# A change to a kernel

A Trainium2 kernel in raw Bass. Each change is traced through the code before it is run; then its result is given, and at the end why.

## The kernel

This version passes the check below. Parts that the changes do not touch are left out, as marked.

~~~python
from contextlib import ExitStack
import numpy as np
import concourse.bass as bass
from concourse import mybir
F32 = mybir.dt.float32
F32R = mybir.dt.float32r
BF16 = mybir.dt.bfloat16
U32 = mybir.dt.uint32
ALU = mybir.AluOpType
ACT = mybir.ActivationFunctionType
AX = mybir.AxisListType
P = 128
# ... lines 13 to 18 stand in the diff
    def __init__(self, nc, start, end):
        self.nc, self.at, self.end = nc, start, end
    def place(self, name, shape, dt=F32):
        size = int(np.prod(shape[1:])) * (2 if dt == BF16 else 4)
        offset = self.at
        self.at += (size + 31) // 32 * 32
        assert self.at <= self.end, (name, self.at, self.end)
        return self.nc.alloc_sbuf_tensor_at(name, shape, dt, offset=offset)
def three(a_hi, a_lo, b_hi, b_lo):
    return [(a_hi, b_hi), (a_hi, b_lo), (a_lo, b_hi)]
def build(nc, x, x_t, w_qkv, w_out, decay_param, gate_t, w_gu, w_down, sg_t, su_t, sd_t, out):
    T, D = x.shape
    E, _, _, GU = w_gu.shape
    I = GU // 2
    SI = sg_t.shape[1]
    BT = 512
    NB = T // BT
    NJ = BT // P
    NT = T // P
    KC = D // P
    SC = SI // P
    IH = I // 2
    SLOTS = E * CAP
    HW = D // HEADS
# ... lines 43 to 63 stand in the diff
    shift = [both.place(f"shift{i}", [P, 1]) for i in range(4)]
    wgu_at = [both.at + 4 * i * KC * GU for i in range(2)]
    wgu_buf = [both.place(f"wgu{i}", [P, KC, GU]) for i in range(2)]
    wdn_buf = [both.place(f"wdn{i}", [IH, 2, D]) for i in range(2)]
    att = Map(nc, both.at, end)
# ... lines 69 to 85 left out
    before = att.place("before", [P, P], BF16)
    not_before = att.place("not_before", [P, P], BF16)
    ones = att.place("ones", [P, P], BF16)
    head_sum = att.place("head_sum", [P, KC, HEADS])
    head_send = att.place("head_send", [HEADS, KC, P], F32R)
    expert_no = att.place("expert_no", [P, E], BF16)
    decay = att.place("decay", [P, KC])
    xres = [att.place(f"xres{i}", [P, D]) for i in range(2)]
    state = att.place("state", [P, KC, 2])
    num = [att.place(f"num{i}", [P, BT]) for i in range(KC + 2)]
    att_hi = att.place("att_hi", [P, KC, BT], F32R)
    att_lo = att.place("att_lo", [P, KC, BT], F32R)
# ... lines 98 to 120 stand in the diff
    hi_at, lo_at = both.at, both.at + KC * chunk
    xs_at = lo_at + KC * chunk
    x_at = xs_at + 2 * BT * 4
    over_lo = Map(nc, lo_at, xs_at)
# ... lines 125 to 128 left out
    over_hi = Map(nc, hi_at, lo_at)
# ... lines 130 to 138 left out
    sd_lo = Map(nc, x_at + 3 * half, x_at + 4 * half).place("sd_lo", [P, SC, D], F32R)
    shared_stage = Map(nc, both.at - 2 * 4 * (KC * GU + 2 * D), both.at)
    sg_stage = shared_stage.place("sg_stage", [P, KC, SI])
    su_stage = shared_stage.place("su_stage", [P, KC, SI])
    sd_stage = shared_stage.place("sd_stage", [P, SC, D])
    late = Map(nc, projected_end, kept_from)
    shared_rows = [late.place(f"shared_rows{b}", [P, NJ, D]) for b in range(EARLY_FIRST)]
    late_weights_at = late.at
    wgu_at += [late.at + 4 * i * KC * GU for i in range(NG - 2)]
# ... lines 148 to 159 stand in the diff
    hid_et = [late.place(f"hid_et{i}", [IH, 2, P]) for i in range(2)]
# ... lines 161 to 166 stand in the diff
    fin_sb = [fin_map.place(f"fin{i}", [P, NJ, D]) for i in range(2)]
    fin_map = Map(nc, late_weights_at, fin_end)
    fin_sb += [fin_map.place(f"fin{i}", [P, NJ, D]) for i in range(2, NB)]
    FINS = len(fin_sb)
    NE, NEO = E, len(eo)
# ... lines 172 to 190 left out
    def tile_of(it, c):
        i = it * KC + c - 2 * KC
        return i if 0 <= i < NT else None
# ... lines 194 to 223 left out
    block_order, fin_order, fins_after = [], [], []
# ... lines 225 to 234 left out
    fin_slot = {b: n for n, b in enumerate(block_order)}
    assert FINS == NB
    NFIN = len(fin_order)
# ... lines 238 to 240 left out
    eo_slot = [e % NEO for e in range(NE)]
    rows_take = {}
    with ExitStack() as ctx:
        def sem(name):
            return ctx.enter_context(nc.semaphore(name))
        def sems(name, n):
            return [sem(f"{name}{i}") for i in range(n)]
        banks = [ctx.enter_context(nc.psum_tensor(f"bank{i}", [P, 512], F32)) for i in range(8)]
        proj_ps, turn_ps, rows_ps, small_ps, send_ps, count_ps = banks[0:3], banks[3], banks[4], banks[5], banks[6], banks[7]
        xg_ps, gu_ps, ht_ps, eo_ps = banks[3], banks[4:6], banks[6], banks[7]
# ... lines 251 to 266 stand in the diff
            sem("xgt_hi_done"), sem("wgu_hi_done"), sem("tanh_e_done"), sem("hid_et_done"), sem("eo_done"))
        stage_lo, x_lo_first, decay_done = sem("stage_lo"), sem("x_lo_first"), sem("decay_done")
        phi_k_done, run_k_done, kv_done, run_kv_done = sem("phi_k_done"), sem("run_k_done"), sem("kv_done"), sem("run_kv_done")
        phi_q_done, qk_done, den_clipped, rden_done, rden_lo_done = (
# ... lines 271 to 279 stand in the diff
        k_mm, v_mm, q_mm, heads_mm, rden_mm, send_mm, out_mm = (
            sem("k_mm"), sem("v_mm"), sem("q_mm"), sem("heads_mm"), sem("rden_mm"), sem("send_mm"), sem("out_mm"))
# ... lines 282 to 288 stand in the diff
        for b in range(NB):
            for c in range(SC):
                freed += [(silu_done, SC * b + c + 1), (hid_s_done, SC * b + c + 1)]
            for j in range(NJ):
                rows_take[b, j] = len(freed)
                freed.append((rows_copied, NJ * b + j + 1) if b < EARLY else (fin_added, fin_no[b, j] + 1))
        def unit_take(b):
            return 3 * STEPS + b * (2 * SC + NJ)
        def x1_slot(i):
            return (NSTAGE + i) % NJ
        block = ctx.enter_context(nc.Block())
        @block.sync
        def _(sp):
            def stage_load(m):
                kind, c, n = stage_items[m]
# ... lines 304 to 346 left out
            def clear_sums(b):
                dst = acc_dram[1][b * BT:(b + 1) * BT, :].rearrange("(p r) (n w) -> p (r n) w", p=P, w=P)
                sp.dma_start(dst, zeros[:, :].unsqueeze(1).to_broadcast([P, BT * D // P // P, P])).then_inc(zeroed, 16)
# ... lines 350 to 355 left out
            def mix(it, c, at):
                tile = out_at(it, c, at)
# ... lines 358 to 364 stand in the diff
                fills = fills_at(it, c)
# ... lines 366 to 374 left out
                if tile is not None:
                    sp.wait_ge(x1t_done, tile + 1)
                    sp.dma_start(x1t_dram[tile // NJ, :, :, tile % NJ * P:(tile % NJ + 1) * P], x1t_sb[tile % 2][:, :, :]).then_inc(x1t_out[tile % 2], 16)
                for at in (0, 2):
                    before_step = (it, c - 1) if c else (it - 1, KC - 1)
                    stored = out_at(*before_step, at)
# ... lines 381 to 387 stand in the diff
                    stage_more(STAGED_FROM[c, 2])
# ... lines 389 to 394 stand in the diff
            sp.dma_start(decay[:, :], decay_param).then_inc(decay_in, 16)
# ... lines 396 to 400 left out
            load_x(1, 0)
# ... lines 402 to 408 stand in the diff
                    if (it, c) == (1, 0):
# ... lines 410 to 412 left out
                        sp.wait_ge(consts, C_ZEROS)
# ... lines 414 to 425 left out
            for lane in range(2):
                sp.wait_ge(x1t_out[lane], 16 * NT // 2)
            for lane in range(NJ):
# ... lines 429 to 439 stand in the diff
                load_down(e)
# ... lines 441 to 444 left out
            for e in range(NE):
                if e + NG < NE:
                    load_gate_up(e + NG)
                if e and e - 1 + ND < NE:
                    load_down(e - 1 + ND)
                for _ in range(fills_of[e]):
                    unit()
            def finish_load(b):
                slot = fin_slot[b]
                sp.wait_ge(rows_added[0], 16 * NE // 2)
                sp.wait_ge(rows_added[1], 16 * (NE // 2 - 1))
                sp.wait_ge(eo_mm, NE)
                src = acc_dram[0][b * BT:(b + 1) * BT, :].rearrange("(j p) d -> p j d", p=P)
                sp.dma_start(fin_sb[slot][:, :, :], src).then_inc(fin_in[slot], 16)
            finished = [0]
            def finish_norm():
                n = finished[0]
                finished[0] += 1
                b, j = fin_order[n]
# ... lines 464 to 470 stand in the diff
                if added[0] - finished[0] > BEHIND:
                    finish_norm()
            for i in range(UNITS_LEFT):
# ... lines 474 to 477 left out
                if i == 0:
                    for b in block_order:
                        finish_load(b)
                for _ in fins_after[i]:
# ... lines 482 to 490 stand in the diff
                kind, c, n = stage_items[m]
                act.wait_ge(stage_in[m % NJ], 16 * (m // NJ + 1))
                if kind == "qkv":
                    act.copy(wqkv_hi[:, 3 * c + n, :, :], x1_sb[m % NJ][:, :].rearrange("p (k n) -> p k n", k=KC)).then_inc(stage_hi, 1)
                elif kind == "x":
                    act.copy(x_hi[0][:, c, :], x1_sb[m % NJ][:, :]).then_inc(stage_hi, 1)
                else:
                    act.copy(wout_hi[:, c, :], x1_sb[m % NJ][:, :]).then_inc(stage_hi, 1)
# ... lines 499 to 546 left out
            def unit():
# ... lines 548 to 567 left out
                for j in (2 * pair, 2 * pair + 1) if b < EARLY else ():
# ... lines 569 to 573 left out
                    if b == 3 and j == 0:
                        act.wait_ge(rest_mm, NT)
                        act.wait_ge(out_mm, NT)
                        act.wait_ge(slot_done, NT)
                    act.copy(shared_rows[b][:, j, :], proj_ps[rows_take[b, j] % 3][:, :]).then_inc(rows_copied, 1)
            def step(it, c):
                working, tile, before_tile = it < NB, tile_of(it, c), tile_of(it, c - 1)
# ... lines 581 to 589 stand in the diff
                if working:
# ... lines 591 to 626 left out
                if c == 0 and 0 <= it - 1 < NB:
                    b = it - 1
                    act.wait_ge(rden_mm, b + 1)
                    if b:
# ... lines 631 to 640 stand in the diff
                split_x(0, k)
# ... lines 642 to 644 left out
            act.activation(decay[:, :], decay[:, :], ACT.Exp, scale=-1.0).then_inc(exp_decay, 1)
# ... lines 646 to 657 left out
            def split_rows(e):
                act.wait_ge(xgt_mm, e + 1)
                if e >= 2:
                    act.wait_ge(gu_mm, e - 1)
                act.copy(xgt_hi[e % 2][:, :, :], xg_ps[:, :].rearrange("p (k s) -> p k s", k=KC)).then_inc(xgt_hi_done, 1)
            def split_expert(e):
                act.wait_ge(gu_in[e % NG], 16 * (e // NG + 1))
                if e >= 2:
                    act.wait_ge(gu_mm, e - 1)
                act.copy(wgu_hi[e % 2][:, :, :], wgu_buf[e % NG][:, :, :]).then_inc(wgu_hi_done, 1)
            def scale_rows(e):
# ... lines 669 to 675 stand in the diff
            act.wait_ge(scattered, 16 * TOP_K * NT)
            for lane in range(2):
                act.wait_ge(x1t_out[lane], 16 * NT // 2)
            for lane in range(NJ):
                act.wait_ge(x1_out[lane], 16 * NT // NJ)
                act.wait_ge(acc_out[lane], 16 * NT // NJ)
            for _ in range(BEFORE_EXPERTS[0]):
                unit()
            act.wait_ge(table_in, 16)
# ... lines 685 to 729 left out
        def _(dve):
            def stage_split(m):
                kind, c, n = stage_items[m]
# ... lines 733 to 815 left out
            def unit():
                b, part = divmod(unit_at[0], UNITS)
                unit_at[0] += 1
                if part < 2 * SC:
# ... lines 820 to 828 left out
                    else:
# ... lines 830 to 834 left out
                        dve.scalar_tensor_tensor(out=hid_s[:, :], in0=silu_s[:, :], scalar=0.5, in1=ps[:, :],
                                                 op0=ALU.mult, op1=ALU.mult).then_inc(hid_s_done, 1)
# ... lines 837 to 842 left out
            def step(it, c):
                working, tile, before_tile = it < NB, tile_of(it, c), tile_of(it, c - 1)
                s = it * KC + c
# ... lines 846 to 872 stand in the diff
                    if s:
                        dve.wait_ge(run_kv_done, s)
                    dve.scalar_tensor_tensor(out=phi_k[:, :], in0=e_sb[0][:, :], scalar=1.0, in1=relu_sb[:, :],
                                             op0=ALU.min, op1=ALU.add).then_inc(phi_k_done, 1)
# ... lines 877 to 888 left out
                if working:
# ... lines 890 to 895 left out
                    dve.tensor_tensor_scan(out=run_k[:, :], data0=dec, data1=phi_k[:, :], initial=state[:, c, 0:1],
                                           op0=ALU.mult, op1=ALU.add).then_inc(run_k_done, 1)
# ... lines 898 to 910 stand in the diff
                    dve.wait_ge(phi_k_done, s + 1)
                    if s:
                        dve.wait_ge(run_kv_done, s)
                    else:
                        dve.wait_ge(consts, C_SEND)
                    dve.tensor_tensor(kv[:, :], phi_k[:, :], proj_ps[1][:, :], ALU.mult).then_inc(kv_done, 1)
# ... lines 917 to 941 left out
                if c == 0 and 0 <= it - 1 < NB:
                    b = it - 1
                    dve.wait_ge(rden_hi_done, b + 1)
                    if b:
# ... lines 946 to 955 stand in the diff
                dve.tensor_tensor(x_lo[0][:, k, :], x_stage[k][:, :], x_hi[0][:, k, :].bitcast(F32), ALU.subtract).then_inc(x_lo_first, 1)
# ... lines 957 to 959 left out
            dve.tensor_scalar(decay[:, :], decay[:, :], 1.0, None, ALU.add).then_inc(decay_done, 1)
            dve.wait_ge(decay_done, 1)
            dve.reciprocal(decay[:, :], decay[:, :]).then_inc(decay_done, 1)
# ... lines 963 to 976 left out
            def split_expert(e):
                dve.wait_ge(wgu_hi_done, e + 1)
                dve.tensor_tensor(wgu_lo[e % NG][:, :, :], wgu_buf[e % NG][:, :, :], wgu_hi[e % 2][:, :, :].bitcast(F32),
# ... lines 980 to 986 stand in the diff
            for lane in range(NJ):
                dve.wait_ge(x1_out[lane], 16 * NT // NJ)
                dve.wait_ge(acc_out[lane], 16 * NT // NJ)
# ... lines 990 to 1027 left out
        def _(pool):
            per_chunk = P // HW
            pool.memset(ident[:, :], 0.0).then_inc(consts, 1)
            pool.wait_ge(consts, 1)
            pool.affine_select(out=ident[:, :], in_=ident[:, :], compare_op=ALU.not_equal, fill=1.0, base=0,
# ... lines 1033 to 1042 stand in the diff
                pool.affine_select(out=head_sum[:, :, :], in_=head_sum[:, :, :], compare_op=ALU.is_ge, fill=0.0, base=base,
                                   pattern=[[sign * HW * per_chunk, KC], [-sign * HW, HEADS]],
                                   channel_multiplier=sign).then_inc(consts, 1)
            mask_f = kv[0:HEADS, :].rearrange("p (k c) -> p k c", k=KC)
            pool.memset(mask_f, 1.0).then_inc(consts, 1)
            for n, (sign, base) in enumerate(((1, 0), (-1, HW - 1))):
                pool.wait_ge(consts, C_SEND - 3 + n)
                pool.affine_select(out=mask_f, in_=mask_f, compare_op=ALU.is_ge, fill=0.0, base=base,
                                   pattern=[[sign * HW * per_chunk, KC], [sign, P]],
# ... lines 1052 to 1065 stand in the diff
                if n >= len(mv):
                    pool.wait_ge(applied, n - len(mv) + 1)
                pool.tensor_scalar(rstd[i][:, :], mv[i][:, 1:2], EPS_NORM, None, ALU.add).then_inc(eps_added, 1)
# ... lines 1069 to 1071 left out
                pool.tensor_scalar(shift[i][:, :], mv[i][:, 0:1], rstd[i][:, 0:1], -1.0, ALU.mult, ALU.mult).then_inc(shift_done, 1)
# ... lines 1073 to 1076 left out
            def step(it, c):
                working, before_tile = it < NB, tile_of(it, c - 1)
# ... lines 1079 to 1088 left out
                if working:
# ... lines 1090 to 1093 left out
                    pool.tensor_tensor(num[s % len(num)][:, :], phi_q[:, :], run_kv[:, :], ALU.mult).then_inc(num_done, 1)
                mix(it, c, 2)
# ... lines 1096 to 1107 stand in the diff
                pool.tensor_tensor(lo[:, :, :], view[:, :, :], hi[:, :, :].bitcast(F32), ALU.subtract).then_inc(shared_split, 1)
            for it in range(NB):
# ... lines 1110 to 1116 left out
                        split_shared(2, "d", sd_hi, sd_lo, sd_stage)
            for it, c in LAST_STEPS:
# ... lines 1119 to 1147 stand in the diff
            add_rows(NE - 1)
            pool.wait_ge(rows_added[0], 16 * NE // 2)
            pool.wait_ge(rows_added[1], 16 * NE // 2)
            merged = 0
            for n in range(NFIN):
                while merged < NB and first_fin[block_order[merged]] <= n + MERGE_AHEAD:
                    b = block_order[merged]
                    merged += 1
                    pool.wait_ge(fin_in[fin_slot[b]], 16)
# ... lines 1157 to 1160 left out
        def _(pe):
# ... lines 1162 to 1179 left out
            def mix(it, c, at):
# ... lines 1181 to 1202 left out
                if sums_at(it, c, at):
                    b = it - 1
                    pe.wait_ge(consts, C_SUM)
                    pe.wait_ge(qk_done, KC * (b + 1))
# ... lines 1207 to 1213 stand in the diff
                        mm = chain(small_ps[:, j * HEADS:(j + 1) * HEADS],
                                   [(qk[(b * KC + k) % len(qk)][:, j * P:(j + 1) * P], head_sum[:, k, :]) for k in range(KC)])
# ... lines 1216 to 1249 left out
            def step(it, c):
                working, tile, before_tile = it < NB, tile_of(it, c), tile_of(it, c - 1)
# ... lines 1252 to 1258 left out
                if working:
# ... lines 1260 to 1262 left out
                if before_tile is not None:
                    i = before_tile
                    pe.wait_ge(any_done, i + 1)
# ... lines 1266 to 1272 stand in the diff
                    pe.wait_ge(consts, C_IDENT)
                    if tile:
                        pe.wait_ge(x1t_done, tile)
                    for k in range(KC):
                        mm = pe.transpose(turn_ps[:, k * P:(k + 1) * P], x1_sb[x1_slot(tile)][:, k * P:(k + 1) * P], ident[:, :])
                    mm.then_inc(turn_mm, 1)
                mix(it, c, 1)
                if working:
# ... lines 1281 to 1292 left out
                if before_tile is not None:
                    i = before_tile
                    pe.wait_ge(placed_done, i + 1)
                    pe.matmul(count_ps[:, 0:E], not_before[:, :], any_choice[i % 2][:, :], start=False, stop=True,
                              skip_group_check=True).then_inc(rest_mm, 1)
                if tile is not None:
                    pe.wait_ge(x1t_done, tile + 1)
                    pe.wait_ge(gate_in, 16)
# ... lines 1301 to 1307 stand in the diff
                for c in range(KC):
# ... lines 1309 to 1311 left out
            def turn_rows(e):
                pe.wait_ge(xg_in[e % NXG], 16 * (e // NXG + 1))
                if e:
                    pe.wait_ge(xgt_lo_done, e)
                for k in range(KC):
                    mm = pe.transpose(xg_ps[:, k * P:(k + 1) * P], xg[e % NXG][:, k * P:(k + 1) * P], ident[:, :])
                mm.then_inc(xgt_mm, 1)
            def down(e):
                pe.wait_ge(hid_et_done, e + 1)
                pe.wait_ge(dn_in[e % ND], 16 * (e // ND + 1))
                if e:
                    pe.wait_ge(eo_done, e)
                chain(eo_ps[:, :], [(hid_et[e % 2][:, k, :], wdn_buf[e % ND][:, k, :]) for k in range(2)]).then_inc(eo_mm, 1)
            for _ in range(BEFORE_EXPERTS[0] + BEFORE_EXPERTS[1]):
# ... lines 1326 to 1332 stand in the diff
            for e in range(NE):
# ... lines 1334 to 1338 left out
                for k in range(KC):
                    products += three(xgt_hi[e % 2][:, k, :], xgt_lo[e % 2][:, k, :], wgu_hi[e % 2][:, k, :], wgu_lo[e % NG][:, k, :])
# ... lines 1341 to 1356 left out
def kernel(**inputs):
# ... lines 1358 to 1361 left out
    B, T, D = x.shape
# ... lines 1363 to 1382 left out
~~~

## The check

Each version is built for the chip and then run in the instruction-level simulator with its race detector on. The run must end, and the outputs must be finite and agree with the reference within bounds. A version can fail by a data race, a semaphore race, a deadlock, NaN or inf, wrong values, a read of memory that it has not written, or a refusal by the build. The simulator fills memory that was never written with NaN and refuses most reads of bytes that still belong to an earlier tile.

## Change 1, to the kernel above

~~~diff
--- before.py
+++ after.py
@@ -13,6 +13,8 @@
 HEADS = 16
 TOP_K = 6
 CAP = 128
+BIG = 1 << 19
+LOWEST, HIGHEST = -3.0e38, 3.0e38
 EPS_NORM = 1e-5
 EPS_DEN = 1e-6
 class Map:
@@ -43,21 +45,21 @@
     TAIL = 2
     EARLY = NB - TAIL
     EARLY_FIRST = min(EARLY, 5)
-    NG, ND, NXG = 4, 4, 4
+    NG, ND, NXG, AHEAD = 4, 3, 5, 3
     STEPS = NB * KC
     UNITS = 2 * SC + NJ // 2
     assert SC < NJ and KC == NJ and SI == GU and NB % 2 == 0
-    x1_dram = nc.dram_tensor("x1_rows", (T, D), F32, kind="Internal").ap()
+    x1_dram = nc.dram_tensor("x1_rows", (T, D + E), F32, kind="Internal").ap()
     x1t_dram = nc.dram_tensor("x1_turned", (NB, P, KC, BT), F32, kind="Internal").ap()
     acc_dram = [nc.dram_tensor(f"acc_rows{i}", (T, D), F32, kind="Internal").ap() for i in range(2)]
-    table_dram = nc.dram_tensor("slot_table", (SLOTS, 2), U32, kind="Internal").ap()
-    table_v = table_dram.rearrange("(s e) w -> s e w", e=E)
+    table_dram = nc.dram_tensor("slot_table", (SLOTS, 1), U32, kind="Internal").ap()
+    table_v = table_dram.rearrange("(s e) w -> s (e w)", e=E)
     wq_v = w_qkv.rearrange("(k p) n -> p k n", p=P)
     start, end = (nc.sbuf_base + 31) // 32 * 32, nc.sbuf_usable_end
     both = Map(nc, start, end)
     ident = both.place("ident", [P, P])
     minus_half = both.place("minus_half", [P, 1])
-    table_sb = both.place("table_sb", [P, E, 2], U32)
+    table_sb = both.place("table_sb", [P, E], U32)
     stats = both.place("stats", [P, 6])
     mv = [both.place(f"mv{i}", [P, 2]) for i in range(4)]
     rstd = [both.place(f"rstd{i}", [P, 1]) for i in range(4)]
@@ -98,23 +100,23 @@
     rden = att.place("rden", [P, NJ, HEADS])
     rden_hi = att.place("rden_hi", [HEADS, BT], F32R)
     rden_lo = att.place("rden_lo", [HEADS, BT], F32R)
+    logits = att.place("logits", [P, E + 2])
+    replaced = att.place("replaced", [P, E + 2])
     neg_max = att.place("neg_max", [P, 1])
     e_route = att.place("e_route", [P, E])
     e_sum = att.place("e_sum", [P, 1])
     r_sum = att.place("r_sum", [P, 1])
-    score = att.place("score", [P, E])
+    score = [att.place(f"score{i}", [P, E]) for i in range(2)]
     top_v = att.place("top_v", [P, 8])
-    top_i = att.place("top_i", [P, 8], U32)
-    top_if = att.place("top_if", [P, TOP_K])
-    chosen = [att.place(f"chosen{i}", [P, TOP_K, E], BF16) for i in range(2)]
     any_choice = [att.place(f"any_choice{i}", [P, E], BF16) for i in range(2)]
-    placed = att.place("placed", [P, TOP_K, E])
-    place = att.place("place", [P, TOP_K])
+    big_no = att.place("big_no", [P, E], BF16)
+    before_end = att.place("before_end", [P, E])
+    nearest = att.place("nearest", [P, 8])
     kept_from = att.at
     x1_sb = [att.place(f"x1_{i}", [P, D]) for i in range(NJ)]
     x1t_sb = [att.place(f"x1t{i}", [P, KC, P]) for i in range(2)]
     slot_of = att.place("slot_of", [P, NT, TOP_K], U32)
-    pairs = att.place("pairs", [P, NT, TOP_K, 2], U32)
+    tokens = att.place("tokens", [P, NT], U32)
     zeros = att.place("zeros", [P, P])
     chunk = 3 * KC * P * 4
     half = KC * BT * 4
@@ -148,12 +150,12 @@
     wgu_buf += [late.place(f"wgu{i}", [P, KC, GU]) for i in range(2, NG)]
     wgu_lo = [Map(nc, at, at + 4 * KC * GU).place(f"wgu_lo{i}", [P, KC, GU], F32R) for i, at in enumerate(wgu_at)]
     wdn_buf += [late.place(f"wdn{i}", [IH, 2, D]) for i in range(2, ND)]
-    xg = [late.place(f"xg{i}", [P, D]) for i in range(NXG - 1)]
-    xg.append(Map(nc, x_at + 4 * half - 4 * D, x_at + 4 * half).place(f"xg{NXG - 1}", [P, D]))
+    xg = [late.place(f"xg{i}", [P, D + E]) for i in range(NXG - 1)]
     xgt_hi = [late.place(f"xgt_hi{i}", [P, KC, P], F32R) for i in range(2)]
     xgt_lo = [late.place(f"xgt_lo{i}", [P, KC, P], F32R) for i in range(2)]
     eo = [Map(nc, x_at + 2 * half - 4 * D, x_at + 2 * half).place("eo0", [P, D]),
-          Map(nc, xs_at + 4 * BT, xs_at + 8 * BT).place("eo1", [P, D]), late.place("eo2", [P, D])]
+          Map(nc, xs_at + 4 * BT, xs_at + 8 * BT).place("eo1", [P, D]),
+          Map(nc, x_at + 4 * half - 4 * D, x_at + 4 * half).place("eo2", [P, D])]
     tanh_e = late.place("tanh_e", [P, I])
     silu_e = late.place("silu_e", [P, I])
     hid_e = [late.place(f"hid_e{i}", [P, I]) for i in range(2)]
@@ -161,6 +163,7 @@
     assert late.at <= kept_from
     late.end = end
     wgu_hi = [late.place(f"wgu_hi{i}", [P, KC, GU], F32R) for i in range(2)]
+    xg.append(late.place(f"xg{NXG - 1}", [P, D + E]))
     fin_end = late.at
     shared_rows += [late.place(f"shared_rows{b}", [P, NJ, D]) for b in range(EARLY_FIRST, EARLY)]
     fin_map = Map(nc, both.at - 2 * 4 * (KC * GU + 2 * D), both.at)
@@ -251,16 +254,17 @@
         decay_in, gate_in, table_cleared, table_in = sem("decay_in"), sem("gate_in"), sem("table_cleared"), sem("table_in")
         shared_in = {name: sem(f"shared_in_{name}") for name in "gud"}
         stage_in, x_in, xres_in = sems("stage_in", NJ), sems("x_in", 2), sems("xres_in", 2)
-        x1_out, acc_out, x1t_out = sems("x1_out", NJ), sems("acc_out", NJ), sems("x1t_out", 2)
+        x1_out, acc_out, x1t_out, score_out = sems("x1_out", NJ), sems("acc_out", NJ), sems("x1t_out", 2), sems("score_out", 2)
         scattered = sem("scattered")
         gu_in, dn_in, xg_in, rows_added = sems("gu_in", NG), sems("dn_in", ND), sems("xg_in", NXG), sems("rows_added", 2)
         zeroed, fin_merged = sem("zeroed"), sems("fin_merged", FINS)
-        x1t_in, fin_in, fin_out = sem("x1t_in"), sems("fin_in", FINS), sems("fin_out", NJ // 2 * FINS)
+        x1t_in, fin_in, fin_out = sem("x1t_in"), sems("fin_in", FINS), sem("fin_out")
         consts, x_lo_done, num_done = sem("consts"), sem("x_lo_done"), sem("num_done")
         eps_added, rstd_done, shift_done, shared_split = sem("eps_added"), sem("rstd_done"), sem("shift_done"), sem("shared_split")
         stage_hi, x_hi_done, exp_decay, phi_parts = sem("stage_hi"), sem("x_hi_done"), sem("exp_decay"), sem("phi_parts")
         state_done, rden_hi_done, att_hi_done, applied = sem("state_done"), sem("rden_hi_done"), sem("att_hi_done"), sem("applied")
-        x1t_done, e_route_done, weight_done = sem("x1t_done"), sem("e_route_done"), sem("weight_done")
+        x1t_done, e_route_done, score_done = sem("x1t_done"), sem("e_route_done"), sem("score_done")
+        logits_done, neg_max_done = sem("logits_done"), sem("neg_max_done")
         shared_hi_done, x1t_hi_done, tanh_done, hid_hi_done, rows_copied = (
             sem("shared_hi_done"), sem("x1t_hi_done"), sem("tanh_done"), sem("hid_hi_done"), sem("rows_copied"))
         xgt_hi_done, wgu_hi_done, tanh_e_done, hid_et_done, eo_done = (
@@ -271,9 +275,9 @@
             sem("phi_q_done"), sem("qk_done"), sem("den_clipped"), sem("rden_done"), sem("rden_lo_done"))
         div_done, att_lo_done, x1_added, stats_done, mv_done = (
             sem("div_done"), sem("att_lo_done"), sem("x1_added"), sem("stats_done"), sem("mv_done"))
-        neg_max_done, chose, any_done, placed_done, slot_done = (
-            sem("neg_max_done"), sem("chose"), sem("any_done"), sem("placed_done"), sem("slot_done"))
-        top_done, place_done, chose_step = sem("top_done"), sem("place_done"), sem("chose_step")
+        top_done, six_kept, six_replaced, any_done, r_sum_done = (
+            sem("top_done"), sem("six_kept"), sem("six_replaced"), sem("any_done"), sem("r_sum_done"))
+        placed_done, nearest_done, slot_done = sem("placed_done"), sem("nearest_done"), sem("slot_done")
         x1t_lo_done, silu_done, hid_s_done, hid_lo_done, fin_added = (
             sem("x1t_lo_done"), sem("silu_done"), sem("hid_s_done"), sem("hid_lo_done"), sem("fin_added"))
         xgt_lo_done, wgu_lo_done, silu_e_done, hid_e_done = sem("xgt_lo_done"), sem("wgu_lo_done"), sem("silu_e_done"), sem("hid_e_done")
@@ -282,7 +286,7 @@
         turn_mm, score_mm, before_mm, rest_mm = sem("turn_mm"), sem("score_mm"), sem("before_mm"), sem("rest_mm")
         g_mm, u_mm, down_mm = sem("g_mm"), sem("u_mm"), sem("down_mm")
         xgt_mm, gu_mm, ht_mm, eo_mm = sem("xgt_mm"), sem("gu_mm"), sem("ht_mm"), sem("eo_mm")
-        C_IDENT, C_BEFORE, C_SUM, C_SEND, C_EXPERT, C_HALF, C_TOKEN, C_TABLE, C_ZEROS = 2, 5, 8, 12, 13, 14, 15, 17, 18
+        C_IDENT, C_BEFORE, C_SUM, C_SEND, C_HALF, C_TOKEN, C_TABLE, C_ZEROS, C_PADS = 2, 10, 13, 17, 18, 19, 20, 21, 22
         freed = []
         for s in range(STEPS):
             freed += [(phi_parts, 2 * s + 1), (kv_done, s + 1), (phi_parts, 2 * s + 2)]
@@ -358,7 +362,7 @@
                 if tile and tile[1] + 2 < NJ:
                     load_xres(tile[0], tile[1] + 2)
             def step(it, c):
-                working, tile = it < NB, tile_of(it, c)
+                working, tile, before_tile = it < NB, tile_of(it, c), tile_of(it, c - 1)
                 ahead = (it + 1) * KC + c + 2
                 if ahead < NB * KC:
                     load_x(ahead // KC, ahead % KC)
@@ -381,7 +385,7 @@
                     if stored:
                         i = stored[0] * NJ + stored[1]
                         sp.wait_ge(applied, i + 1)
-                        sp.dma_start(x1_dram[i * P:(i + 1) * P, :], x1_sb[x1_slot(i)][:, :]).then_inc(x1_out[x1_slot(i)], 16)
+                        sp.dma_start(x1_dram[i * P:(i + 1) * P, 0:D], x1_sb[x1_slot(i)][:, :]).then_inc(x1_out[x1_slot(i)], 16)
                         sp.dma_start(acc_dram[0][i * P:(i + 1) * P, :], x1_sb[x1_slot(i)][:, :]).then_inc(acc_out[x1_slot(i)], 16)
                 mix(it, c, 1)
                 if it == 0:
@@ -389,6 +393,10 @@
                 if fills[2]:
                     unit()
                 mix(it, c, 2)
+                if before_tile is not None:
+                    i = before_tile
+                    sp.wait_ge(score_done, i + 1)
+                    sp.dma_start(x1_dram[i * P:(i + 1) * P, D:D + E], score[i % 2][:, :]).then_inc(score_out[i % 2], 16)
                 if c == 1 and 0 <= it - 1 < NB:
                     load_xres(it - 1, 0)
                     load_xres(it - 1, 1)
@@ -402,7 +410,7 @@
             load_x(1, 1)
             sp.dma_start(gate_sb[:, :, :], gate_t.rearrange("(k p) n -> p k n", p=P)).then_inc(gate_in, 16)
             sp.wait_ge(consts, C_TABLE)
-            sp.dma_start(table_v, table_sb[:, :, :]).then_inc(table_cleared, 16)
+            sp.dma_start(table_v, table_sb[:, :]).then_inc(table_cleared, 16)
             for it in range(NB):
                 for c in range(KC):
                     step(it, c)
@@ -429,11 +437,10 @@
                 sp.wait_ge(x1_out[lane], 16 * NT // NJ)
                 sp.wait_ge(acc_out[lane], 16 * NT // NJ)
             sp.wait_ge(scattered, 16 * TOP_K * NT)
-            sp.dma_start(table_sb[:, :, :], table_v).then_inc(table_in, 16)
+            sp.dma_start(table_sb[:, :], table_v).then_inc(table_in, 16)
             sp.wait_ge(rest_mm, NT)
             sp.wait_ge(out_mm, NT)
             sp.wait_ge(slot_done, NT)
-            sp.wait_ge(weight_done, NT)
             for e in range(2, NG):
                 load_gate_up(e)
             for e in range(2, ND):
@@ -464,7 +471,7 @@
                 if j % 2:
                     dst = out[b * BT + (j - 1) * P:b * BT + (j + 1) * P, :].rearrange("(j p) d -> p j d", p=P)
                     sp.wait_ge(applied, NT + n + 1)
-                    sp.dma_start(dst, fin_sb[fin_slot[b]][:, j - 1:j + 1, :]).then_inc(fin_out[2 * fin_slot[b] + j // 2], 16)
+                    sp.dma_start(dst, fin_sb[fin_slot[b]][:, j - 1:j + 1, :]).then_inc(fin_out, 16)
             added = [0]
             def finish_tile():
                 added[0] += 1
@@ -482,9 +489,7 @@
                     finish_tile()
             while finished[0] < NFIN:
                 finish_norm()
-            for b in block_order:
-                for half_of in range(2):
-                    sp.wait_ge(fin_out[2 * fin_slot[b] + half_of], 16)
+            sp.wait_ge(fin_out, 16 * NFIN // 2)
         @block.scalar
         def _(act):
             def stage_split(m):
@@ -581,9 +586,11 @@
                 s = it * KC + c
                 if before_tile is not None:
                     i = before_tile
-                    act.wait_ge(top_done, i + 1)
-                    act.wait_ge(consts, C_TOKEN)
-                    act.copy(pairs[:, i, :, 1].bitcast(F32), top_v[:, 0:TOP_K]).then_inc(weight_done, 1)
+                    act.wait_ge(r_sum_done, i + 1)
+                    act.wait_ge(e_route_done, i + 1)
+                    if i >= 2:
+                        act.wait_ge(score_out[i % 2], 16 * (i // 2))
+                    act.activation(score[i % 2][:, :], e_route[:, :], ACT.Copy, scale=r_sum[:, 0:1]).then_inc(score_done, 1)
                 if it + 1 < NB:
                     split_x(it + 1, c)
                 fills = fills_at(it, c)
@@ -631,10 +638,18 @@
                         act.wait_ge(send_mm, KC * b)
                     act.copy(rden_hi[:, :], send_ps[0:HEADS, :]).then_inc(rden_hi_done, 1)
                 if tile is not None:
+                    act.wait_ge(score_mm, tile + 1)
+                    act.wait_ge(consts, C_PADS)
+                    if tile:
+                        act.wait_ge(any_done, tile)
+                    act.copy(logits[:, 0:E], small_ps[:, 0:E]).then_inc(logits_done, 1)
+                    act.wait_ge(top_done, tile + 1)
+                    act.activation(neg_max[:, :], top_v[:, 0:1], ACT.Copy, scale=-1.0).then_inc(neg_max_done, 1)
                     act.wait_ge(neg_max_done, tile + 1)
                     if tile:
-                        act.wait_ge(chose, tile)
-                    act.activation(e_route[:, :], small_ps[:, 0:E], ACT.Exp, bias=neg_max[:, 0:1],
+                        act.wait_ge(r_sum_done, tile)
+                        act.wait_ge(score_done, tile)
+                    act.activation(e_route[:, :], logits[:, 0:E], ACT.Exp, bias=neg_max[:, 0:1],
                                    accum_out=e_sum[:, :]).then_inc(e_route_done, 1)
                 mix(it, c, 2)
             for k in range(2):
@@ -669,7 +684,7 @@
                 act.wait_ge(eo_mm, e + 1)
                 if e >= NEO:
                     act.wait_ge(rows_added[e % 2], 16 * ((e - NEO) // 2 + 1))
-                act.activation(eo[eo_slot[e]][:, :], eo_ps[:, :], ACT.Copy, scale=table_sb[:, e, 1:2].bitcast(F32)).then_inc(eo_done, 1)
+                act.activation(eo[eo_slot[e]][:, :], eo_ps[:, :], ACT.Copy, scale=xg[e % NXG][:, D + e:D + e + 1]).then_inc(eo_done, 1)
             act.wait_ge(rest_mm, NT)
             act.wait_ge(out_mm, NT)
             act.wait_ge(slot_done, NT)
@@ -846,27 +861,19 @@
                 dec = decay[:, c:c + 1].to_broadcast([P, BT])
                 if before_tile is not None:
                     i = before_tile
-                    dve.wait_ge(e_route_done, i + 1)
-                    dve.reciprocal(r_sum[:, :], e_sum[:, :]).then_inc(chose_step, 1)
-                    dve.wait_ge(chose_step, 4 * i + 1)
-                    dve.tensor_scalar(score[:, :], e_route[:, :], r_sum[:, 0:1], None, ALU.mult).then_inc(chose, 1)
-                    dve.wait_ge(chose, i + 1)
-                    if i:
-                        dve.wait_ge(weight_done, i)
-                    dve.max(top_v[:, :], score[:, :]).then_inc(top_done, 1)
                     dve.wait_ge(top_done, i + 1)
-                    dve.max_index(top_i[:, :], top_v[:, :], score[:, :]).then_inc(chose_step, 1)
-                    dve.wait_ge(chose_step, 4 * i + 2)
-                    dve.tensor_copy(top_if[:, :], top_i[:, 0:TOP_K]).then_inc(chose_step, 1)
-                    dve.wait_ge(chose_step, 4 * i + 3)
-                    dve.wait_ge(consts, C_EXPERT)
+                    dve.memset(top_v[:, TOP_K:8], LOWEST).then_inc(six_kept, 1)
+                    dve.wait_ge(six_kept, i + 1)
+                    dve.match_replace(out=replaced[:, :], in_to_replace=top_v[:, :], in_values=logits[:, :],
+                                      imm_value=HIGHEST).then_inc(six_replaced, 1)
+                    dve.wait_ge(six_replaced, i + 1)
                     if i >= 2:
                         dve.wait_ge(rest_mm, i - 1)
-                    dve.tensor_tensor(chosen[i % 2][:, :, :], expert_no[:, :].unsqueeze(1).to_broadcast([P, TOP_K, E]),
-                                      top_if[:, :].unsqueeze(2).to_broadcast([P, TOP_K, E]), ALU.is_equal).then_inc(chose_step, 1)
-                    dve.wait_ge(chose_step, 4 * i + 4)
-                    dve.tensor_reduce(any_choice[i % 2][:, :], chosen[i % 2][:, :, :].rearrange("p k e -> p e k"),
-                                      AX.X, ALU.max).then_inc(any_done, 1)
+                    dve.tensor_tensor(any_choice[i % 2][:, :], logits[:, 0:E], replaced[:, 0:E], ALU.not_equal).then_inc(any_done, 1)
+                    dve.wait_ge(e_route_done, i + 1)
+                    if i:
+                        dve.wait_ge(score_done, i)
+                    dve.reciprocal(r_sum[:, :], e_sum[:, :]).then_inc(r_sum_done, 1)
                 fills = fills_at(it, c)
                 if working:
                     dve.wait_ge(phi_parts, 2 * s + 1)
@@ -898,13 +905,16 @@
                 if before_tile is not None:
                     i = before_tile
                     dve.wait_ge(before_mm, i + 1)
-                    dve.tensor_tensor(placed[:, :, :], chosen[i % 2][:, :, :],
-                                      count_ps[:, 0:E].unsqueeze(1).to_broadcast([P, TOP_K, E]), ALU.mult).then_inc(placed_done, 1)
+                    dve.wait_ge(any_done, i + 1)
+                    if i:
+                        dve.wait_ge(nearest_done, i)
+                    dve.tensor_tensor(before_end[:, :], any_choice[i % 2][:, :], count_ps[:, 0:E], ALU.mult).then_inc(placed_done, 1)
                     dve.wait_ge(placed_done, i + 1)
-                    dve.tensor_reduce(place[:, :], placed[:, :, :], AX.X, ALU.add).then_inc(place_done, 1)
-                    dve.wait_ge(place_done, i + 1)
-                    dve.scalar_tensor_tensor(out=slot_of[:, i, :], in0=place[:, :], scalar=float(E), in1=top_if[:, :],
-                                             op0=ALU.mult, op1=ALU.add).then_inc(slot_done, 1)
+                    if i:
+                        dve.wait_ge(slot_done, i)
+                    dve.max(nearest[:, :], before_end[:, :]).then_inc(nearest_done, 1)
+                    dve.wait_ge(nearest_done, i + 1)
+                    dve.tensor_scalar(slot_of[:, i, :], nearest[:, 0:TOP_K], -1.0, float(BIG), ALU.mult, ALU.add).then_inc(slot_done, 1)
                 split_att()
                 if working:
                     dve.wait_ge(v_mm, s + 1)
@@ -946,10 +956,11 @@
                         dve.wait_ge(send_mm, KC * b)
                     dve.tensor_tensor(rden_lo[:, :], send_ps[0:HEADS, :], rden_hi[:, :].bitcast(F32), ALU.subtract).then_inc(rden_lo_done, 1)
                 if tile is not None:
-                    dve.wait_ge(score_mm, tile + 1)
+                    dve.wait_ge(logits_done, tile + 1)
                     if tile:
-                        dve.wait_ge(e_route_done, tile)
-                    dve.tensor_reduce(neg_max[:, :], small_ps[:, 0:E], AX.X, ALU.max, negate=True).then_inc(neg_max_done, 1)
+                        dve.wait_ge(six_replaced, tile)
+                        dve.wait_ge(neg_max_done, tile)
+                    dve.max(top_v[:, :], logits[:, 0:E]).then_inc(top_done, 1)
                 mix(it, c, 2)
             for k in range(2):
                 dve.wait_ge(x_hi_done, k + 1)
@@ -980,7 +991,7 @@
                                   ALU.subtract).then_inc(wgu_lo_done, 1)
             dve.wait_ge(rest_mm, NT)
             dve.wait_ge(out_mm, NT)
-            dve.wait_ge(weight_done, NT)
+            dve.wait_ge(score_done, NT)
             dve.wait_ge(scattered, 16 * TOP_K * NT)
             for lane in range(2):
                 dve.wait_ge(x1t_out[lane], 16 * NT // 2)
@@ -1033,10 +1044,18 @@
                                pattern=[[-1, P]], channel_multiplier=1).then_inc(consts, 1)
             pool.memset(ones[:, :], 1.0).then_inc(consts, 1)
             pool.wait_ge(consts, 3)
-            pool.affine_select(out=before[:, :], in_=ones[:, :], compare_op=ALU.is_ge, fill=0.0, base=-1,
+            pool.memset(before[:, :], float(-E)).then_inc(consts, 1)
+            pool.memset(not_before[:, :], float(-E)).then_inc(consts, 1)
+            pool.wait_ge(consts, 5)
+            pool.affine_select(out=before[:, :], in_=before[:, :], compare_op=ALU.is_ge, fill=0.0, base=-1,
                                pattern=[[1, P]], channel_multiplier=-1).then_inc(consts, 1)
-            pool.affine_select(out=not_before[:, :], in_=ones[:, :], compare_op=ALU.is_ge, fill=0.0, base=0,
+            pool.affine_select(out=not_before[:, :], in_=not_before[:, :], compare_op=ALU.is_ge, fill=0.0, base=0,
                                pattern=[[-1, P]], channel_multiplier=1).then_inc(consts, 1)
+            pool.iota(expert_no[:, :], pattern=[[1, E]], base=0, channel_multiplier=0,
+                      allow_small_or_imprecise_dtypes=True).then_inc(consts, 1)
+            pool.wait_ge(consts, 8)
+            pool.tensor_scalar(expert_no[:, :], expert_no[:, :], -1.0 / P, None, ALU.mult).then_inc(consts, 1)
+            pool.memset(big_no[:, :], float(BIG // P)).then_inc(consts, 1)
             pool.memset(head_sum[:, :, :], 1.0).then_inc(consts, 1)
             for n, (sign, base) in enumerate(((1, 0), (-1, HW - 1))):
                 pool.wait_ge(consts, C_SUM - 2 + n)
@@ -1052,14 +1071,12 @@
                                    channel_multiplier=-sign * HW).then_inc(consts, 1)
             pool.wait_ge(consts, C_SEND - 1)
             pool.tensor_copy(head_send[:, :, :], mask_f).then_inc(consts, 1)
-            pool.iota(expert_no[:, :], pattern=[[1, E]], base=0, channel_multiplier=0,
-                      allow_small_or_imprecise_dtypes=True).then_inc(consts, 1)
             pool.memset(minus_half[:, :], -0.5).then_inc(consts, 1)
-            pool.iota(pairs[:, :, :, 0], pattern=[[P, NT], [0, TOP_K]], base=0, channel_multiplier=1).then_inc(consts, 1)
-            pool.iota(table_sb[:, :, 0], pattern=[[0, E]], base=T, channel_multiplier=0).then_inc(consts, 1)
-            pool.iota(table_sb[:, :, 1], pattern=[[0, E]], base=0, channel_multiplier=0).then_inc(consts, 1)
+            pool.iota(tokens[:, :], pattern=[[P, NT]], base=0, channel_multiplier=1).then_inc(consts, 1)
+            pool.iota(table_sb[:, :], pattern=[[0, E]], base=T, channel_multiplier=0).then_inc(consts, 1)
             pool.memset(zeros[:, :], 0.0).then_inc(consts, 1)
-            pool.wait_ge(consts, C_ZEROS)
+            pool.memset(logits[:, E:E + 2], LOWEST).then_inc(consts, 1)
+            pool.wait_ge(consts, C_PADS)
             def norm(n):
                 i = n % len(mv)
                 pool.wait_ge(mv_done, n + 1)
@@ -1096,12 +1113,11 @@
                 if before_tile is not None:
                     i = before_tile
                     pool.wait_ge(slot_done, i + 1)
-                    pool.wait_ge(weight_done, i + 1)
                     if i == 0:
                         pool.wait_ge(table_cleared, 16)
                     for k in range(TOP_K):
                         pool.indirect_dma_start(
-                            table_dram, bass.IndirectOffsetOnAxis(slot_of[:, i, k:k + 1], 0), pairs[:, i, k, :], None,
+                            table_dram, bass.IndirectOffsetOnAxis(slot_of[:, i, k:k + 1], 0), tokens[:, i:i + 1], None,
                             bounds_check=SLOTS - 1, oob_is_err=False).then_inc(scattered, 16)
             def split_shared(n, name, hi, lo, view):
                 pool.wait_ge(shared_hi_done, n + 1)
@@ -1119,29 +1135,31 @@
                 step(it, c)
             def gather(e):
                 if e >= NXG:
-                    pool.wait_ge(xgt_mm, e - NXG + 1)
+                    pool.wait_ge(eo_done, e - NXG + 1)
                 pool.indirect_dma_start(
-                    xg[e % NXG][:, :], None, x1_dram, bass.IndirectOffsetOnAxis(table_sb[:, e, 0:1], 0),
+                    xg[e % NXG][:, :], None, x1_dram, bass.IndirectOffsetOnAxis(table_sb[:, e:e + 1], 0),
                     bounds_check=T - 1, oob_is_err=False).then_inc(xg_in[e % NXG], 16)
             def add_rows(e):
                 pool.wait_ge(eo_done, e + 1)
                 if e >= 2:
                     pool.wait_ge(rows_added[e % 2], 16 * (e // 2))
                 pool.indirect_dma_start(
-                    acc_dram[e % 2], bass.IndirectOffsetOnAxis(table_sb[:, e, 0:1], 0), eo[eo_slot[e]][:, :], None,
+                    acc_dram[e % 2], bass.IndirectOffsetOnAxis(table_sb[:, e:e + 1], 0), eo[eo_slot[e]][:, :], None,
                     bounds_check=T - 1, oob_is_err=False, compute_op=ALU.add).then_inc(rows_added[e % 2], 16)
             pool.wait_ge(rest_mm, NT)
             pool.wait_ge(out_mm, NT)
             for lane in range(NJ):
                 pool.wait_ge(x1_out[lane], 16 * NT // NJ)
                 pool.wait_ge(acc_out[lane], 16 * NT // NJ)
+            for lane in range(2):
+                pool.wait_ge(score_out[lane], 16 * NT // 2)
             pool.wait_ge(zeroed, 16 * NB)
             pool.wait_ge(table_in, 16)
-            for e in range(NXG - 1):
+            for e in range(AHEAD):
                 gather(e)
             for e in range(NE):
-                if e + NXG - 1 < NE:
-                    gather(e + NXG - 1)
+                if e + AHEAD < NE:
+                    gather(e + AHEAD)
                 if e >= 2:
                     add_rows(e - 2)
             add_rows(NE - 2)
@@ -1207,7 +1225,7 @@
                     if at:
                         pe.wait_ge(den_clipped, 2 * b + 1)
                     elif tile_of(it, -1) is not None:
-                        pe.wait_ge(e_route_done, tile_of(it, -1) + 1)
+                        pe.wait_ge(logits_done, tile_of(it, -1) + 1)
                     elif b:
                         pe.wait_ge(den_clipped, 2 * b)
                     for j in range(at * NJ // 2, (at + 1) * NJ // 2):
@@ -1266,7 +1284,10 @@
                     pe.wait_ge(consts, C_BEFORE)
                     if i:
                         pe.wait_ge(placed_done, i)
-                    pe.matmul(count_ps[:, 0:E], before[:, :], any_choice[i % 2][:, :], start=i == 0, stop=True,
+                    if i == 0:
+                        pe.matmul(count_ps[:, 0:E], ones[:, :], big_no[:, :], start=True, stop=False)
+                        pe.matmul(count_ps[:, 0:E], ones[:, :], expert_no[:, :], start=False, stop=False)
+                    pe.matmul(count_ps[:, 0:E], before[:, :], any_choice[i % 2][:, :], start=False, stop=True,
                               skip_group_check=i > 0).then_inc(before_mm, 1)
                 if tile is not None:
                     pe.wait_ge(applied, tile + 1)
@@ -1301,7 +1322,7 @@
                     if c == 0 and it - 1 < NB:
                         pe.wait_ge(den_clipped, 2 * it)
                     elif tile:
-                        pe.wait_ge(e_route_done, tile)
+                        pe.wait_ge(logits_done, tile)
                     chain(small_ps[:, 0:E], [(x1t_sb[tile % 2][:, k, :], gate_sb[:, k, :]) for k in range(KC)]).then_inc(score_mm, 1)
                 mix(it, c, 2)
             for it in range(NB):
@@ -1326,7 +1347,7 @@
                 unit()
             pe.wait_ge(x1t_done, NT)
             pe.wait_ge(slot_done, NT)
-            pe.wait_ge(weight_done, NT)
+            pe.wait_ge(score_done, NT)
             turn_rows(0)
             for _ in range(BEFORE_EXPERTS[2]):
                 unit()
~~~

### Trace

1. The diff, hunk by hunk.
 - Constants `BIG`, `LOWEST`, `HIGHEST`. `ND` 4→3, `NXG` 4→5, `AHEAD` 3.
 - `x1_dram` rows grow to D+E; the table shrinks to one word per slot.
 - att region: `logits`, `replaced`, two `score`, `big_no`, `before_end`, `nearest` arrive; `top_i`, `top_if`, `chosen`, `placed`, `place` go; `pairs` becomes `tokens`.
 - late region: `xg` is [P, D+E], `xg4` follows `wgu_hi`, `eo2` moves to the end of the x area.
 - Semaphores: `score_out` pair, single `fin_out`, new `consts` numbers, routing semaphores renamed.
 - SP stores score columns; ACT makes logits, neg_max, exp, score; DVE does top-8, match_replace, placement; Pool builds constants, scatters, gathers; PE seeds `count_ps` (bank 7) with two matmuls.

2. `consts` by hand. ident 1–2, ones 3, the two -E memsets 4–5, selects 6–7, iota 8, scaled `expert_no` 9, `big_no` 10 = C_BEFORE. head_sum 11, selects after waits 11 and 12 give 12, 13 = C_SUM. Mask 14, selects 15–16, copy 17 = C_SEND. minus_half 18, tokens 19, table 20, zeros 21, logits pads 22 = C_PADS. Every number agrees.

3. Slot arithmetic. The seeds give 128·(2^19/128) − e = BIG − e; `before` adds −E per earlier chosen token. `before_end` keeps this where chosen, otherwise 0. `dve.max` yields six positive values, provided E·count stays below BIG, and −1·v + BIG is e + E·count. That matches table order `(s e)`. Integers of this size are exact in fp32. `not_before` then adds the remainder; DVE's read lies between `before_mm` and `placed_done`. `start=True` occurs only on the first seed, so later matmuls accumulate as the Trainium skill's PSUM page describes. Values close.

4. Top-6 selection. After `dve.memset(top_v[:, TOP_K:8], LOWEST)`, could the last two keys strike real logits? They match `logits[:, E:E+2]`, which Pool fills before 22, and ACT waits C_PADS before `logits_done`. Six real columns change to HIGHEST, so `not_equal` gives six ones.

5. Reuse of routing buffers. ACT rewrites `logits` after `any_done ≥ tile`; its own exp was observed through `e_route_done`. `top_v` is rewritten after `six_replaced` and `neg_max_done`. neg_max reads column 0 while the memset touches columns 6–7: disjoint. `e_sum` and `e_route` wait `r_sum_done` and `score_done`; `r_sum` waits `score_done ≥ i`; `any_choice` waits `rest_mm ≥ i−1` from i=2. Each has its line.

6. Bank 4 (`small_ps`). PE previously waited `e_route_done`; now `logits_done`. Exp no longer reads PSUM, so the copy is the last PSUM reader of the logits. The head sums wait `logits_done` or `den_clipped`. No bank conflict appears.

7. Does a wait cycle arise? Within a step, DVE makes `any_done` and `r_sum` from work ACT finished in the previous step; ACT makes `score`, then SP stores it. ACT's `top_done` wait needs `logits_done`, which it has already issued, and `six_replaced` and `neg_max_done` of the tile before. No cycle.

8. Semaphores fed by DMA. `score_out[i % 2]`: at i=2 ACT waits 16, at i=3 lane 1 waits 16, at i=NT−1 it waits 16·(NT/2−1). One DMA per lane is in flight. `fin_out` is shared by several DMAs, but its only wait is for the whole total 16·NFIN/2, which no partial mixture can reach.

9. Gathers. Initially 0,1,2; at loop e, `gather(e+3)` waits `eo_done ≥ e−1` from gather 5 on, and the same loop's `add_rows(e−2)` needs that value too. `eo_done` follows both the PE transposes and ACT's scale read of `xg`. Pool waits x1_out, acc_out and both `score_out` lanes first. DRAM rows are complete when read.

10. Who else may overwrite `score` while its last DMAs read it? `late` overlays att from `projected_end`, and `wgu_hi` begins at `late.at`, which is at most `kept_from`; `late.end = end` lets it cross. D = 512, since KC = NJ = 4. E is not printed; take 64 as a trial. late before `wgu_hi` changes by −4096 (wdn) −2048 (eo2) + 4·2304 − 3·2048 = −3072. att up to `kept_from` loses 3168 (chosen 1536, placed 1536, three times 32) and gains 1248: −1920. The gap `kept_from − late.at` grows by 1152, from at least 0.

11. After `score1`, att holds top_v 32, any_choice 256, big_no 128, before_end 256, nearest 32: 704 bytes. `score1` is at kept_from −960 to −704 and `score0` at −1216 to −960. `wgu_hi0` starts at kept_from −1152 or lower and has 16·GU bytes. With GU = 256 or 384 the pair of buffers is 8 or 12 KiB, so it covers `score1` unless the gap is much larger. E=32 gives a larger growth, 2624, with the same overlap. E=128 would shrink the gap by 1792 and leave it undecided.

12. Is ACT ordered after those DMAs? `act.copy(wgu_hi[e % 2]...)` for e=0 waits only `gu_in`. Before it ACT waits `rest_mm`, `out_mm`, `slot_done`, `scattered`, `x1t_out`, `x1_out`, `acc_out`, `table_in`. None is `score_out`. ACT's routing waits stop at 16·(NT/2−1) per lane, so DMAs NT−2 and NT−1 remain unobserved. SP's `table_in` load does not wait for them, and the DMA page of the Trainium skill says one queue does not order completion: only the completion semaphore does.

13. One path could close it: Pool's `score_out` wait → gather(0) → `xg_in` → turn_rows(0) → `xgt_mm` → `split_rows(0)`, if ACT calls that before `split_expert(0)`. The calls, lines 685–729, are left out. A hint exists: PE runs `BEFORE_EXPERTS[0] + BEFORE_EXPERTS[1]` units before `turn_rows(0)`, while ACT runs only `[0]` before its `table_in` wait. Work placed between the two groups on ACT cannot wait for `xgt_mm` if PE's second group needs ACT, which fits `split_expert(0)` there. That is inference, not a printed call.

14. The remaining late writers. SP's loads of `wgu2`, `wgu3` and `wdn2` lie low in late, far from `score`; gathers follow `score_out`; xgt, hid and tanh follow the gathers. `eo2` takes the tail formerly used by `xg3`, beyond `sd_lo` since SC < 4. DVE's `score_done` covers ACT's write, not the store.

15. Weighing: arithmetic, counts and waits inside routing hold. The suspect is ACT's first `wgu_hi` write over `score` bytes still being read by the last score stores, with no `score_out` wait on ACT. It rests on E and on the hidden order of the first split calls; the forecast is a data race, with moderate confidence.

Verdict before the run: it fails with a data race (chance of passing: 38 in 100).

### Result

The version failed with a data race.

~~~text
RaceCondition: Single-core race (core 0)
WRITE(fin5_192) without proper synchronization with prior op READ(xg3_169) which is Activation instruction #884, but this WRITE is only synchronized with Activation instructions through #883. The current op is SDMA packets on HWDGE queue of SP (qSPDynamicHW) engines 0,1,2,3,4,5,6,7,8,9,10,11,12,13,14,15 (#364 on engine 0).
Prior Instruction I-3453 : ACT Activation wait:S[rows_added1]>=496 out=[dt.float32@eo0_174_set:[[512, 128], [1, 512]]] in=[dt.float32@bank7_set:[[512, 128], [1, 512]], 0, dt.float32@xg3_169_set+575:[[576, 128], [1, 1]], 0] func=ActivationFunctionType.Copy  update:S[eo_done]++1
Current Instruction I-917 :  SP DMACopy wait:S[eo_mm]>=64 out=[dt.float32@fin5_192_set:[[2048, 128], [512, 4], [1, 512]]] in=[dt.float32@acc_rows0_set+1048576:[[512, 128], [65536, 4], [1, 512]]] queue=qSPDynamicHW mode=Copy oob_is_err=True cce_op=AluOpType.bypass single_packet=False ant_dge_precooked=True  update:S[fin_in5]+=16
~~~

## Trying a fix

No step of the trace reached this place. The prior instruction is ACT's `scale_rows(63)`: its `rows_added1>=496` is 16·((63−3)//2+1), and it reads column 575 = 512+63 of `xg3`, since 63 % 5 = 3. The current instruction is SP's load of `fin5`, which overlays `xg3` and waits `eo_mm>=64`. That count says PE's last `down` has finished; ACT's scale read itself waits for the same count, so load and read are unordered. `rows_added[1]` is awaited only to 16·31, which leaves out expert 63. The change's `scale=xg[e % NXG][:, D + e:D + e + 1]` made ACT the last reader of `xg`; `gather` was moved to `eo_done`, `finish_load` was not. SP must observe `eo_done` at `NE`. This also covers PE, because `scale_rows` waits `eo_mm` first.

~~~diff
--- before.py
+++ after.py
@@ -461,5 +461,5 @@
                 sp.wait_ge(rows_added[0], 16 * NE // 2)
                 sp.wait_ge(rows_added[1], 16 * (NE // 2 - 1))
-                sp.wait_ge(eo_mm, NE)
+                sp.wait_ge(eo_done, NE)
                 src = acc_dram[0][b * BT:(b + 1) * BT, :].rearrange("(j p) d -> p j d", p=P)
                 sp.dma_start(fin_sb[slot][:, :, :], src).then_inc(fin_in[slot], 16)
~~~

`eo_done` rises once per expert, so 64 means that every scale read is over, and through ACT's own `eo_mm` wait that PE has finished with the weights. The new risk is a cycle if left-out ACT units ahead of `scale_rows(63)` need an SP load issued after `finish_load`; the existing wait on PE makes that unlikely. A later race over the merged rows could still have been hidden. Passing is likely. Chance of passing: 85 in 100.

The patched version passed the check.

The pass confirms that waiting `eo_done` to `NE` closes the reported race and builds no deadlock; the patched version was not run on a chip. The patch cures the fault and keeps the change whole. It gives up an overlap: every final load now follows ACT's last scaling, even those into `fin0` and `fin1`, which lie over expert weights and hold no `xg`. The forecast's doubt about ACT units concerned left-out lines.

## Why change 1 failed

The rule is that a buffer's space may be overwritten only after every read of it has finished, and that an overwriter on another engine than the reader must be ordered after each read, by a wait on its completion or on something that itself follows it. The Trainium skill's architecture page says engines are ordered only by semaphores and that unsynchronised access to the same memory is a real hazard.

Before the change the scale came from `table_sb`, placed in `both` ahead of the overlaid weight buffers, and PE's transpose was the last reader of `xg`, which `eo_mm` covered.

A chip could scale the last expert by overwritten values (not run).

The trace in hindsight. The forecast was right, but by a wrong cause: steps 10 to 13 and 15 blame `wgu_hi` over `score`; the pair reported is `fin5` over `xg3`. Step 9 held the key, that `eo_done` follows "ACT's scale read of `xg`", but tested only gathers as overwriters. Step 14 is false in "The remaining late writers": its list omits the `fin_sb` loads. Step 6 misnumbers the bank: `small_ps` is `banks[5]`, and `banks[4]` is `rows_ps`; its waits are as printed. Step 10's trial E = 64 is confirmed by `S[eo_mm]>=64`. Step 13 rested on left-out calls and a guess about `split_expert(0)`. Step 12 is false in "remain unobserved": the last score stores and SP's table load each cover 128 partitions and run on the same 16 rings of SP's queue. Within one ring a later packet's write comes after an earlier packet's read, so `act.wait_ge(table_in, 16)`, which precedes every call of ACT's `split_expert`, puts the `wgu_hi` writes after the stores' reads of `score`, whether or not the two overlap. Queue order leaves open only whether the stores' writes to DRAM have landed, and this hazard does not turn on them. That the last stores are issued before the table load rests on SP's final `step` calls, which are left out. The patched version leaves the score lines untouched and passed, in agreement with this.

To carry over. When an operand moves into a buffer whose space is later reused, give that buffer its new last reader and recheck every later overwriter's wait, including the final-phase loads: a wait on the producer's matmul does not cover the engine that reads afterwards.
